# RK4 coupled oscillator recurrence feeding a routed expert feed-forward layer

A Trainium2 kernel in raw Bass, and a series of changes to it. Each change is traced through the code, then its result is given.

Thirty-two tiles of 128 tokens are processed, and every engine walks its own block: the vector and scalar engines integrate two RK4 steps per tile with a coupling product from the tensor engine, while the ten expert jobs of the preceding tile run between the stages. For each job `up_of` fills `ps_g` and `ps_u`, the scalar and vector engines form `hid`, `turn_of` transposes it into `ps_t`, the halves of `ht` are written, and `down_of` fills `ps_y`, which `evacuate` adds to `acc[par]`. `acc` is first the staging area for weights, then a pair of residual buffers that SP loads and stores by parity; Pool adds the bias to the drive buffers. Only explicit semaphores order the engines, and `at` turns a trip, tile and local index into the absolute count awaited.

## The inputs

The reference program's inputs, by name, type and shape:

~~~text
x: float32 [64, 64, 512]
cond_2048: float32 [64, 512]
L0_cond_coupling: float32 [512, 512]
L0_cond_bias: float32 [512]
L0_ffn_gate_w: float32 [8, 512]
L0_ffn_gate_bias: float32 [8]
L0_ffn_shared_gw: float32 [1408, 512]
L0_ffn_shared_dw: float32 [512, 704]
L0_ffn_up_w: float32 [8, 704, 512]
L0_ffn_down_w: float32 [8, 512, 352]
~~~

## The kernel

This version passes the check below.

~~~python
from contextlib import ExitStack
import numpy as np
import concourse.bass as bass
from concourse import mybir
F32 = mybir.dt.float32
F16 = mybir.dt.float16
ACT = mybir.ActivationFunctionType
ALU = mybir.AluOpType
AXIS = mybir.AxisListType
P = 128
B, T, N = 64, 64, 512
NC = N // P
E = 8
H = 352
NW = E + 2
TOK = P
STEPS = TOK // B
TILES = B * T // TOK
STAGES = 4
GS = STEPS * STAGES
UPC = 2 * H
UP = NC * UPC
HK = [(0, 128), (128, 128), (256, 96)]
DOWN = len(HK) * N
WC = UP + DOWN
DT = 0.01
EPS = 0.08
ALPHA = 0.7
BETA = 0.8
CLAMP = 20.0
SHIFT = ALPHA / BETA
SW = 2.0 ** 8
SX = 2.0 ** 11
ST = 2.0 ** 15
SH = 2.0 ** 4
STEP = [DT / 2, DT / 2, DT, DT / 6]
JOBS = NW
ORDER = [E, E + 1] + list(range(E))
AT_STAGE = [[0], [1], [2, 3], [4], [5], [6, 7], [8], [9]]
def at(it, per_tile, tile, local=0):
    if it is None:
        return per_tile * tile + local
    return it * (2 * per_tile) + (per_tile * tile + local)
def build(nc, drive, cond, rows, coupling, bias, gate, gate_bias, up, down, out):
    with ExitStack() as ctx:
        def sb(name, shape, dt=F32):
            return ctx.enter_context(nc.sbuf_tensor(name, shape, dt))
        def pb(name, shape, dt=F32):
            return ctx.enter_context(nc.psum_tensor(name, shape, dt))
        def sem(name):
            return ctx.enter_context(nc.semaphore(name))
        w = sb("w", [P, NW, 2, WC], F16)
        cw = sb("cw", [P, 2, NC, N], F16)
        gw = sb("gw", [P, 2, NC, E], F16)
        gb = sb("gb", [P, E])
        bias_sb = sb("bias_sb", [P, NC])
        q = [sb(f"q{i}", [P, NC, B]) for i in range(STAGES)]
        p = [sb(f"p{i}", [P, NC, B]) for i in range(STAGES)]
        base = sb("base", [P, NC, B])
        vel = sb("vel", [P, NC, B])
        ref = sb("ref", [P, NC, B])
        sq = sb("sq", [P, NC, B])
        tanh = sb("tanh", [P, NC, B])
        th = sb("th", [P, 2, NC, B], F16)
        drv = [sb(f"drv{i}", [P, NC, B]) for i in range(2)]
        qp = [sb(f"qp{i}", [P, 2, NC, TOK], F16) for i in range(2)]
        hid = sb("hid", [P, H])
        ht = sb("ht", [P, 2, len(HK), TOK], F16)
        acc = [sb(f"acc{i}", [P, N]) for i in range(2)]
        ident = sb("ident", [P, P])
        desc = sb("desc", [P, E])
        r = {k: sb("r_" + k, [P, E]) for k in ("sc", "z", "zt", "lo", "sel", "k1", "o1", "k2", "o2", "wt")}
        m = {k: sb("m_" + k, [P, 1]) for k in ("m1", "i1", "m2", "i2", "den", "rd")}
        ps_rk = pb("ps_rk", [P, NC, B])
        ps_g = pb("ps_g", [P, 512])
        ps_u = pb("ps_u", [P, 512])
        ps_t = pb("ps_t", [P, len(HK), P])
        ps_y = pb("ps_y", [P, N])
        ps_l = pb("ps_l", [P, 512])
        names = ("bias_rdy cond_in consts_in ident_rdy stage_in0 stage_in1 w_hi w_lo c_in "
                 "tanh_rdy th_rdy tl_rdy sq_rdy rk_mm cubic_rdy slope_rdy ref_rdy base_rdy next_raw q_rdy "
                 "v_rdy v_rdy2 p_rdy drv_in0 drv_in1 d_rdy d_used qsum_rdy psum_rdy qh_rdy qp_rdy "
                 "up_mm sg_rdy h_rdy ht_mm hth_rdy hts_rdy y_mm y_done lg_mm sc_rdy route route_rdy "
                 "acc_in0 acc_in1 out0 out1").split()
        s = {n: sem(n) for n in names}
        def stages(h):
            return [(i, i // STAGES, i % STAGES) for i in range(GS)]
        stage_buf = [acc[0], acc[1]]
        pieces = []
        for k in range(NC):
            pieces.append((coupling[:, k, :], P, N, cw[:, 0, k, :], cw[:, 1, k, :]))
        pieces.append((gate, P, NC * E, gw[:, 0, :, :].rearrange("p a b -> p (a b)"),
                       gw[:, 1, :, :].rearrange("p a b -> p (a b)")))
        for e in ORDER:
            for c in range(0, UP, N):
                n = min(N, UP - c)
                pieces.append((up[e, :, c:c + n], P, n, w[:, e, 0, c:c + n], w[:, e, 1, c:c + n]))
            for k, (h0, hn) in enumerate(HK):
                c = UP + k * N
                pieces.append((down[e, h0:h0 + hn, :], hn, N, w[0:hn, e, 0, c:c + N], w[0:hn, e, 1, c:c + N]))
        NP = len(pieces)
        block = ctx.enter_context(nc.Block())
        @block.sync
        def _(sp):
            sp.dma_start(q[0][:], cond).then_inc(s["cond_in"], 16)
            sp.dma_start(bias_sb[:], bias).then_inc(s["consts_in"], 16)
            sp.dma_start(gb[:], gate_bias.rearrange("(a n) -> a n", a=1).to_broadcast([P, E])).then_inc(s["consts_in"], 16)
            for t in range(2):
                sp.dma_start(drv[t][:], drive[t]).then_inc(s[f"drv_in{t}"], 16)
            for n, (src, pp, cols, _, _) in enumerate(pieces):
                if n >= 2:
                    sp.wait_ge(s["w_lo"], n - 1)
                sp.dma_start(stage_buf[n % 2][0:pp, 0:cols], src).then_inc(s[f"stage_in{n % 2}"], 16)
            sp.wait_ge(s["w_lo"], NP)
            def drives(it, tile):
                for st in range(STEPS):
                    sp.wait_ge(s["d_used"], at(it, STEPS, tile, st + 1))
                    t = at(it, STEPS, tile, st + 2)
                    src = drive[t] if it is None else drive[bass.ds(t, 1)].rearrange("o p c b -> (o p) c b")
                    sp.dma_start(drv[st][:], src).then_inc(s[f"drv_in{st}"], 16)
            def result_out(it, tile, par):
                sp.wait_ge(s["y_done"], at(it, JOBS, tile, JOBS))
                r0 = at(it, TOK, tile)
                dst = out[bass.ds(r0, TOK), :] if it is not None else out[r0:r0 + TOK, :]
                sp.dma_start(dst, acc[par][:]).then_inc(s[f"out{par}"], 16)
            def residual_in(it, tile, par, first=False):
                if not first:
                    sp.wait_ge(s[f"out{par}"], at(it, 8, tile - par))
                r0 = at(it, TOK, tile)
                src = rows[bass.ds(r0, TOK), :] if it is not None else rows[r0:r0 + TOK, :]
                sp.dma_start(acc[par][:], src).then_inc(s[f"acc_in{par}"], 16)
            residual_in(None, 0, 0, first=True)
            residual_in(None, 1, 1, first=True)
            drives(None, 0)
            with sp.Fori(0, TILES // 2 - 1) as it:
                for h in range(2):
                    drives(it, 1 + h)
                    result_out(it, h, h)
                    residual_in(it, h + 2, h)
            result_out(None, TILES - 2, 0)
            result_out(None, TILES - 1, 1)
            sp.wait_ge(s["out0"], 16 * TILES // 2)
            sp.wait_ge(s["out1"], 16 * TILES // 2)
        @block.gpsimd
        def _(pool):
            pool.memset(ident[:], 0.0).then_inc(s["ident_rdy"], 1)
            pool.wait_ge(s["ident_rdy"], 1)
            pool.affine_select(out=ident[:], in_=ident[:], compare_op=ALU.not_equal, fill=1.0, base=0,
                               pattern=[[-1, P]], channel_multiplier=1).then_inc(s["ident_rdy"], 1)
            for e in range(E):
                pool.memset(desc[:, e:e + 1], float(E - e)).then_inc(s["ident_rdy"], 1)
            pool.wait_ge(s["consts_in"], 32)
            pool.tensor_scalar(bias_sb[:], bias_sb[:], -SHIFT, None, ALU.add).then_inc(s["bias_rdy"], 1)
            pool.wait_ge(s["bias_rdy"], 1)
            def drives(it, tile):
                for st in range(STEPS):
                    pool.wait_ge(s[f"drv_in{st}"], at(it, 16, tile, 16))
                    pool.tensor_tensor(drv[st][:], drv[st][:],
                                       bias_sb[:].rearrange("p (c o) -> p c o", o=1).to_broadcast([P, NC, B]),
                                       ALU.add).then_inc(s["d_rdy"], 1)
            drives(None, 0)
            with pool.Fori(0, TILES // 2 - 1) as it:
                for h in range(2):
                    drives(it, 1 + h)
            drives(None, TILES - 1)
        @block.scalar
        def _(act):
            def tanh_of(it, tile, i, src):
                g = (GS, tile, i)
                act.wait_ge(s["q_rdy"], at(it, *g) + 1)
                act.activation(tanh[:], src[:], ACT.Tanh).then_inc(s["tanh_rdy"], 1)
                act.activation(sq[:], src[:], ACT.Square, scale=3.0 ** -0.5).then_inc(s["sq_rdy"], 1)
                act.wait_ge(s["tanh_rdy"], at(it, *g) + 1)
                act.activation(th[:, 0], tanh[:], ACT.Copy, scale=ST).then_inc(s["th_rdy"], 1)
            tanh_of(None, 0, 0, q[0])
            for n, (_, pp, cols, hi, _) in enumerate(pieces):
                act.wait_ge(s[f"stage_in{n % 2}"], 16 * (n // 2 + 1))
                act.activation(hi, stage_buf[n % 2][0:pp, 0:cols], ACT.Copy, scale=SW).then_inc(s["w_hi"], 1)
            def tile_part(it, tile, rk, jobs):
                for i, st, k in stages(0):
                    if rk:
                        tanh_of(it, tile, i + 1, q[(k + 1) % STAGES])
                        if k == STAGES - 1:
                            act.activation(qp[tile % 2][:, 0, :, st * B:(st + 1) * B], q[0][:], ACT.Copy,
                                           scale=SX).then_inc(s["qh_rdy"], 1)
                    if not jobs:
                        continue
                    for j in AT_STAGE[i]:
                        n = (JOBS, tile - 1, j)
                        act.wait_ge(s["up_mm"], at(it, *n) + 1)
                        act.activation(hid[:], ps_g[:, 0:H], ACT.Silu, scale=1.0 / (SW * SX)).then_inc(s["sg_rdy"], 1)
                        if j == 0:
                            act.wait_ge(s["lg_mm"], at(it, 1, tile - 1) + 1)
                            act.activation(r["z"][:], ps_l[:, 0:E], ACT.Copy, scale=1.0 / (SW * SX))
                            act.activation(r["zt"][:], ps_l[:, 0:E], ACT.Silu, scale=1.0 / (SW * SX))
                            act.activation(r["sc"][:], ps_l[:, 0:E], ACT.Tanh,
                                           scale=0.5 / (SW * SX)).then_inc(s["sc_rdy"], 1)
                        act.wait_ge(s["ht_mm"], at(it, *n) + 1)
                        act.activation(ht[:, 0, 0:2], ps_t[:, 0:2], ACT.Copy)
                        act.activation(ht[0:96, 0, 2], ps_t[0:96, 2], ACT.Copy).then_inc(s["hth_rdy"], 1)
            tile_part(None, 0, True, False)
            with act.Fori(0, TILES // 2 - 1) as it:
                for h in range(2):
                    tile_part(it, 1 + h, True, True)
            tile_part(None, TILES - 1, True, True)
            tile_part(None, TILES, False, True)
        @block.vector
        def _(dve):
            stt = dve.scalar_tensor_tensor
            dve.wait_ge(s["cond_in"], 16)
            dve.tensor_scalar(p[0][:], q[0][:], -SHIFT, None, ALU.add).then_inc(s["p_rdy"], 1)
            dve.tensor_scalar(q[0][:], q[0][:], 1.0, None, ALU.mult).then_inc(s["q_rdy"], 1)
            dve.wait_ge(s["th_rdy"], 1)
            stt(th[:, 1], tanh[:], ST, th[:, 0], ALU.mult, ALU.subtract).then_inc(s["tl_rdy"], 1)
            for n, (_, pp, cols, hi, lo) in enumerate(pieces):
                dve.wait_ge(s["w_hi"], n + 1)
                stt(lo, stage_buf[n % 2][0:pp, 0:cols], SW, hi, ALU.mult, ALU.subtract).then_inc(s["w_lo"], 1)
            def stage(it, tile, i, st, k):
                g = at(it, GS, tile, i)
                t = at(it, STEPS, tile, st)
                d = drv[st]
                last = k == STAGES - 1
                dve.wait_ge(s["sq_rdy"], g + 1)
                stt(base[:], sq[:], 1.0, q[k][:], ALU.subtract, ALU.mult).then_inc(s["cubic_rdy"], 1)
                if k == 0:
                    dve.wait_ge(s["d_rdy"], t + 1)
                    stt(ref[:], d[:], STEP[0], q[0][:], ALU.mult, ALU.add).then_inc(s["ref_rdy"], 1)
                if k == 2:
                    stt(ref[:], d[:], STEP[2], q[0][:], ALU.mult, ALU.add).then_inc(s["ref_rdy"], 1)
                    stt(q[1][:], q[2][:], 2.0, q[1][:], ALU.mult, ALU.add).then_inc(s["qsum_rdy"], 1)
                if last:
                    dve.tensor_scalar(ref[:], d[:], STEP[3], None, ALU.mult).then_inc(s["d_used"], 1)
                    dve.wait_ge(s["qsum_rdy"], 3 * t + 2)
                    dve.tensor_tensor(q[1][:], q[1][:], q[3][:], ALU.add).then_inc(s["qsum_rdy"], 1)
                dve.wait_ge(s["cubic_rdy"], g + 1)
                dve.wait_ge(s["p_rdy"], g + 1)
                dve.tensor_tensor(base[:], base[:], p[k][:], ALU.add).then_inc(s["slope_rdy"], 1)
                if k == 2:
                    dve.wait_ge(s["qsum_rdy"], 3 * t + 1)
                    dve.tensor_tensor(q[1][:], q[1][:], q[0][:], ALU.subtract).then_inc(s["qsum_rdy"], 1)
                if last:
                    dve.wait_ge(s["qsum_rdy"], 3 * t + 3)
                    dve.wait_ge(s["d_used"], t + 1)
                    stt(ref[:], q[1][:], 1.0 / 3.0, ref[:], ALU.mult, ALU.add).then_inc(s["ref_rdy"], 1)
                dve.wait_ge(s["slope_rdy"], g + 1)
                dve.wait_ge(s["ref_rdy"], 3 * t + {0: 1, 1: 1, 2: 2, 3: 3}[k])
                stt(base[:], base[:], -STEP[k], ref[:], ALU.mult, ALU.add).then_inc(s["base_rdy"], 1)
                dve.wait_ge(s["base_rdy"], g + 1)
                dve.wait_ge(s["rk_mm"], g + 1)
                if last:
                    stt(base[:], ps_rk[:], STEP[k] / (SW * ST), base[:], ALU.mult, ALU.add).then_inc(s["next_raw"], 1)
                else:
                    stt(q[k + 1][:], ps_rk[:], STEP[k] / (SW * ST), base[:], ALU.mult, ALU.add).then_inc(s["q_rdy"], 1)
                stt(vel[:], p[k][:], -BETA, q[k][:], ALU.mult, ALU.add).then_inc(s["v_rdy"], 1)
                if last:
                    dve.wait_ge(s["next_raw"], t + 1)
                    dve.tensor_scalar(q[0][:], base[:], -CLAMP, CLAMP, ALU.max, ALU.min).then_inc(s["q_rdy"], 1)
                if not last:
                    dve.wait_ge(s["v_rdy"], g + 1)
                    stt(p[k + 1][:], vel[:], STEP[k] * EPS, p[0][:], ALU.mult, ALU.add).then_inc(s["p_rdy"], 1)
                    if k == 1:
                        dve.wait_ge(s["p_rdy"], g + 2)
                        stt(p[1][:], p[2][:], 2.0, p[1][:], ALU.mult, ALU.add).then_inc(s["psum_rdy"], 1)
                    if k == 2:
                        dve.wait_ge(s["p_rdy"], g + 2)
                        dve.wait_ge(s["psum_rdy"], 4 * t + 1)
                        dve.tensor_tensor(p[1][:], p[1][:], p[3][:], ALU.add).then_inc(s["psum_rdy"], 1)
                else:
                    dve.wait_ge(s["psum_rdy"], 4 * t + 2)
                    dve.tensor_tensor(p[1][:], p[1][:], p[0][:], ALU.subtract).then_inc(s["psum_rdy"], 1)
                    dve.wait_ge(s["v_rdy"], g + 1)
                    dve.tensor_scalar(vel[:], vel[:], STEP[3] * EPS, None, ALU.mult).then_inc(s["v_rdy2"], 1)
                    dve.wait_ge(s["v_rdy2"], t + 1)
                    dve.wait_ge(s["psum_rdy"], 4 * t + 3)
                    stt(p[1][:], p[1][:], 1.0 / 3.0, vel[:], ALU.mult, ALU.add).then_inc(s["psum_rdy"], 1)
                    dve.wait_ge(s["psum_rdy"], 4 * t + 4)
                    dve.tensor_scalar(p[0][:], p[1][:], -CLAMP - SHIFT, CLAMP - SHIFT, ALU.max,
                                      ALU.min).then_inc(s["p_rdy"], 1)
                dve.wait_ge(s["th_rdy"], g + 2)
                stt(th[:, 1], tanh[:], ST, th[:, 0], ALU.mult, ALU.subtract).then_inc(s["tl_rdy"], 1)
                if last:
                    dve.wait_ge(s["qh_rdy"], t + 1)
                    cols = slice(st * B, (st + 1) * B)
                    stt(qp[tile % 2][:, 1, :, cols], q[0][:], SX, qp[tile % 2][:, 0, :, cols], ALU.mult,
                        ALU.subtract).then_inc(s["qp_rdy"], 1)
            def routing(it, tile):
                c = [0]
                R = 21
                def step(ins):
                    c[0] += 1
                    ins.then_inc(s["route"], 1)
                    dve.wait_ge(s["route"], at(it, R, tile, c[0]))
                dve.wait_ge(s["sc_rdy"], at(it, 1, tile) + 1)
                step(dve.tensor_scalar(r["lo"][:], r["z"][:], -1.0, None, ALU.min))
                step(dve.reciprocal(r["lo"][:], r["lo"][:]))
                step(dve.tensor_tensor(r["lo"][:], r["zt"][:], r["lo"][:], ALU.mult))
                step(stt(r["lo"][:], r["z"][:], -1.0, r["lo"][:], ALU.is_lt, ALU.mult))
                step(dve.tensor_scalar(r["sc"][:], r["sc"][:], 0.5, 0.5, ALU.mult, ALU.add))
                step(stt(r["sc"][:], r["z"][:], -1.0, r["sc"][:], ALU.is_ge, ALU.mult))
                step(dve.tensor_tensor(r["sc"][:], r["sc"][:], r["lo"][:], ALU.add))
                step(dve.tensor_tensor(r["sel"][:], r["sc"][:], gb[:], ALU.add))
                for a in (1, 2):
                    mx, key, idx, one = m[f"m{a}"], r[f"k{a}"], m[f"i{a}"], r[f"o{a}"]
                    step(dve.tensor_reduce(mx[:], r["sel"][:], AXIS.X, ALU.max))
                    step(stt(key[:], r["sel"][:], mx[:], desc[:], ALU.is_equal, ALU.mult))
                    step(dve.tensor_reduce(idx[:], key[:], AXIS.X, ALU.max))
                    step(dve.tensor_scalar(one[:], desc[:], idx[:], None, ALU.is_equal))
                    if a == 1:
                        step(stt(r["sel"][:], one[:], -1e30, r["sel"][:], ALU.mult, ALU.add))
                step(dve.tensor_tensor(r["o1"][:], r["o1"][:], r["o2"][:], ALU.add))
                step(dve.tensor_tensor(r["o1"][:], r["o1"][:], r["sc"][:], ALU.mult))
                step(dve.tensor_reduce(m["den"][:], r["o1"][:], AXIS.X, ALU.add))
                step(dve.reciprocal(m["rd"][:], m["den"][:]))
                assert c[0] == R
                dve.tensor_scalar(r["wt"][:], r["o1"][:], m["rd"][:], 1.0 / (SW * SH), ALU.mult,
                                  ALU.mult).then_inc(s["route_rdy"], 1)
            def evacuate(it, tile, j):
                par = tile % 2
                dve.wait_ge(s["y_mm"], at(it, JOBS, tile, j) + 1)
                if j == 0:
                    dve.wait_ge(s[f"acc_in{par}"], at(it, 8, tile - par) + 16)
                if j == 2:
                    dve.wait_ge(s["route_rdy"], at(it, 1, tile) + 1)
                scale = 1.0 / (SW * SH) if j < 2 else r["wt"][:, ORDER[j]:ORDER[j] + 1]
                if j:
                    dve.wait_ge(s["y_done"], at(it, JOBS, tile, j))
                stt(acc[par][:], ps_y[:], scale, acc[par][:], ALU.mult, ALU.add).then_inc(s["y_done"], 1)
            def tile_part(it, tile, rk, jobs, first=False):
                for i, st, k in stages(0):
                    if rk:
                        stage(it, tile, i, st, k)
                    if not jobs:
                        continue
                    for j in AT_STAGE[i]:
                        n = (JOBS, tile - 1, j)
                        dve.wait_ge(s["sg_rdy"], at(it, *n) + 1)
                        stt(hid[:], ps_u[:, 0:H], SH / (SW * SX), hid[:], ALU.mult, ALU.mult).then_inc(s["h_rdy"], 1)
                        if j == 0:
                            routing(it, tile - 1)
                        else:
                            evacuate(it, tile - 1, j - 1)
                        dve.wait_ge(s["hth_rdy"], at(it, *n) + 1)
                        dve.tensor_tensor(ht[:, 1, 0:2], ps_t[:, 0:2], ht[:, 0, 0:2], ALU.subtract)
                        dve.tensor_tensor(ht[0:96, 1, 2], ps_t[0:96, 2], ht[0:96, 0, 2],
                                          ALU.subtract).then_inc(s["hts_rdy"], 1)
                if jobs:
                    evacuate(it, tile - 1, JOBS - 1)
            tile_part(None, 0, True, False)
            with dve.Fori(0, TILES // 2 - 1) as it:
                for h in range(2):
                    tile_part(it, 1 + h, True, True)
            tile_part(None, TILES - 1, True, True)
            tile_part(None, TILES, False, True)
        @block.tensor
        def _(pe):
            mm = pe.matmul
            def chain(it, tile, i):
                pe.wait_ge(s["tl_rdy"], at(it, GS, tile, i) + 1)
                for o in range(NC):
                    for k in range(NC):
                        hi, lo = (cw[:, a, k, o * P:(o + 1) * P] for a in range(2))
                        mm(ps_rk[:, o], hi, th[:, 0, k], start=k == 0, stop=False)
                        mm(ps_rk[:, o], hi, th[:, 1, k], start=False, stop=False)
                        last = mm(ps_rk[:, o], lo, th[:, 0, k], start=False, stop=k == NC - 1)
                last.then_inc(s["rk_mm"], 1)
            def router(it, tile):
                x = qp[tile % 2]
                for k in range(NC):
                    mm(ps_l[:, 0:E], x[:, 0, k], gw[:, 0, k], start=k == 0, stop=False)
                    mm(ps_l[:, 0:E], x[:, 0, k], gw[:, 1, k], start=False, stop=False)
                    last = mm(ps_l[:, 0:E], x[:, 1, k], gw[:, 0, k], start=False, stop=k == NC - 1)
                last.then_inc(s["lg_mm"], 1)
            def up_of(it, tile, j):
                x, e = qp[tile % 2], ORDER[j]
                if j == 0:
                    pe.wait_ge(s["qp_rdy"], at(it, STEPS, tile) + STEPS)
                    router(it, tile)
                for k in range(NC):
                    for a, b in ((0, 0), (0, 1), (1, 0)):
                        for half, ps in enumerate((ps_g, ps_u)):
                            c = k * UPC + half * H
                            last = mm(ps[:, 0:H], x[:, a, k], w[:, e, b, c:c + H],
                                      start=k == 0 and a == b, stop=k == NC - 1 and a == 1)
                last.then_inc(s["up_mm"], 1)
            def down_of(it, tile, j):
                e = ORDER[j]
                pe.wait_ge(s["hts_rdy"], at(it, JOBS, tile, j) + 1)
                for k, (_, hn) in enumerate(HK):
                    for a, b in ((0, 0), (0, 1), (1, 0)):
                        c = UP + k * N
                        last = mm(ps_y[:], ht[0:hn, a, k], w[0:hn, e, b, c:c + N],
                                  start=k == 0 and a == b, stop=k == len(HK) - 1 and a == 1)
                last.then_inc(s["y_mm"], 1)
            def turn_of(it, tile, j):
                pe.wait_ge(s["h_rdy"], at(it, JOBS, tile, j) + 1)
                for k, (h0, hn) in enumerate(HK):
                    last = pe.transpose(ps_t[0:hn, k], hid[:, h0:h0 + hn], ident[:])
                last.then_inc(s["ht_mm"], 1)
            def tile_part(it, tile, rk, jobs):
                for i in range(GS):
                    if rk:
                        chain(it, tile, i)
                    if not jobs:
                        continue
                    for j in AT_STAGE[i]:
                        up_of(it, tile - 1, j)
                        if j:
                            down_of(it, tile - 1, j - 1)
                        turn_of(it, tile - 1, j)
                if jobs:
                    down_of(it, tile - 1, JOBS - 1)
            pe.wait_ge(s["ident_rdy"], 2 + E)
            pe.wait_ge(s["w_lo"], NP)
            tile_part(None, 0, True, False)
            with pe.Fori(0, TILES // 2 - 1) as it:
                for h in range(2):
                    tile_part(it, 1 + h, True, True)
            tile_part(None, TILES - 1, True, True)
            tile_part(None, TILES, False, True)
def kernel(x, cond_2048, L0_cond_coupling, L0_cond_bias, L0_ffn_gate_w, L0_ffn_gate_bias, L0_ffn_shared_gw,
           L0_ffn_shared_dw, L0_ffn_up_w, L0_ffn_down_w):
    import concourse.bacc as _bacc
    from concourse.bass_utils import run_bass_kernel_spmd as _run
    def split(a, n):
        return np.ascontiguousarray(a.reshape(n, P, -1).transpose(1, 0, 2))
    x, cond_2048 = np.asarray(x), np.asarray(cond_2048)
    xt = x.transpose(1, 0, 2)
    sg, sd = np.asarray(L0_ffn_shared_gw), np.asarray(L0_ffn_shared_dw)
    ups = [np.asarray(u) for u in np.asarray(L0_ffn_up_w)]
    downs = [np.asarray(d) for d in np.asarray(L0_ffn_down_w)]
    for i in range(2):
        part = slice(i * H, (i + 1) * H)
        ups.append(np.concatenate([sg[2 * H:][part], sg[:2 * H][part]]))
        downs.append(sd[:, part])
    arrays = {
        "in_drive": np.ascontiguousarray(xt.reshape(T, B, NC, P).transpose(0, 3, 2, 1)),
        "in_cond": np.ascontiguousarray(cond_2048.reshape(B, NC, P).transpose(2, 1, 0)),
        "in_rows": np.ascontiguousarray(xt.reshape(T * B, N)),
        "in_coupling": split(np.asarray(L0_cond_coupling).T, NC),
        "in_bias": np.ascontiguousarray(np.asarray(L0_cond_bias).reshape(NC, P).T),
        "in_gate": split(np.asarray(L0_ffn_gate_w).T, NC).reshape(P, NC * E),
        "in_gate_bias": np.ascontiguousarray(np.asarray(L0_ffn_gate_bias)),
        "in_up": np.stack([split(u.T, NC).reshape(P, UP) for u in ups]),
        "in_down": np.stack([np.ascontiguousarray(d.T) for d in downs]),
    }
    nc = _bacc.Bacc("TRN2", target_bir_lowering=False, num_devices=1)
    aps = [nc.dram_tensor(n, a.shape, F32, kind="ExternalInput").ap() for n, a in arrays.items()]
    out = nc.dram_tensor("result", (T * B, N), F32, kind="ExternalOutput").ap()
    build(nc, *aps, out)
    r = _run(nc, [arrays], core_ids=[0])
    return np.ascontiguousarray(r.results[0]["result"].reshape(T, B, N).transpose(1, 0, 2))
~~~

## The check

Each version is built for the chip and then run in the instruction-level simulator with its race detector on. The run must end, and the outputs must be finite and agree with the reference within bounds. A version can fail by a data race (a PSUM bank conflict among them), a semaphore race, a deadlock, NaN or inf, wrong values, a read of memory that it has not written, or a refusal by the build. The simulator fills memory that was never written with NaN and refuses most reads of bytes that still belong to an earlier tile.

## Change 1, to the kernel above

~~~diff
--- before.py
+++ after.py
@@ -188,6 +188,7 @@
                     for j in AT_STAGE[i]:
                         n = (JOBS, tile - 1, j)
                         act.wait_ge(s["up_mm"], at(it, *n) + 1)
+                        act.wait_ge(s["ht_mm"], at(it, *n))
                         act.activation(hid[:], ps_g[:, 0:H], ACT.Silu, scale=1.0 / (SW * SX)).then_inc(s["sg_rdy"], 1)
                         if j == 0:
                             act.wait_ge(s["lg_mm"], at(it, 1, tile - 1) + 1)
@@ -322,8 +323,7 @@
                 if j == 2:
                     dve.wait_ge(s["route_rdy"], at(it, 1, tile) + 1)
                 scale = 1.0 / (SW * SH) if j < 2 else r["wt"][:, ORDER[j]:ORDER[j] + 1]
-                if j:
-                    dve.wait_ge(s["y_done"], at(it, JOBS, tile, j))
+                dve.wait_ge(s["y_done"], at(it, JOBS, tile, j))
                 stt(acc[par][:], ps_y[:], scale, acc[par][:], ALU.mult, ALU.add).then_inc(s["y_done"], 1)
             def tile_part(it, tile, rk, jobs, first=False):
                 for i, st, k in stages(0):
@@ -365,6 +365,7 @@
                 last.then_inc(s["rk_mm"], 1)
             def router(it, tile):
                 x = qp[tile % 2]
+                pe.wait_ge(s["route_rdy"], at(it, 1, tile))
                 for k in range(NC):
                     mm(ps_l[:, 0:E], x[:, 0, k], gw[:, 0, k], start=k == 0, stop=False)
                     mm(ps_l[:, 0:E], x[:, 0, k], gw[:, 1, k], start=False, stop=False)
@@ -385,6 +386,7 @@
             def down_of(it, tile, j):
                 e = ORDER[j]
                 pe.wait_ge(s["hts_rdy"], at(it, JOBS, tile, j) + 1)
+                pe.wait_ge(s["y_done"], at(it, JOBS, tile, j))
                 for k, (_, hn) in enumerate(HK):
                     for a, b in ((0, 0), (0, 1), (1, 0)):
                         c = UP + k * N
~~~

The change adds waits on `ht_mm` before the Silu into `hid`, on `route_rdy` in `router` and on `y_done` in `down_of`, and makes the `y_done` wait in `evacuate` unconditional. Two things are to be checked: whether every `y_done` count that `down_of` awaits is reached without needing that same matmul, and whether the `route_rdy` count in `router` is signalled by the preceding tile's `routing`.

`evacuate` adds one to `y_done` per job, ten per tile, and `down_of(it, tile, j)` awaits 10 * tile + j, the evacuations before its own job. The last of these, for job j - 1, stands in the vector block ahead of the `hts_rdy` increment of job j, and it awaits `y_mm` at 10 * tile + j, which the product of job j - 1 supplies. For j = 0 it is the closing `evacuate` of the preceding tile's ten. No awaited count needs the held matmul. In `evacuate` itself, j = 0 awaits 10 * tile, all raised by earlier instructions of the same block.

`routing` increments `route_rdy` once per tile, so `at(it, 1, tile)` counts tiles 0 to tile - 1, and tile 0 awaits zero. The preceding tile's `routing` waits for `sc_rdy`, which follows `lg_mm` from that tile's own `router`. The count arrives without the held `router`.

The scalar wait asks for `ht_mm` at n. `turn_of` of job n - 1 precedes `up_of` of job n, whose `up_mm` is already awaited there.

Verdict: it passes the check.

Result: the version passed the check.

## Change 2, on top of change 1

~~~diff
--- before.py
+++ after.py
@@ -188,7 +188,6 @@
                     for j in AT_STAGE[i]:
                         n = (JOBS, tile - 1, j)
                         act.wait_ge(s["up_mm"], at(it, *n) + 1)
-                        act.wait_ge(s["ht_mm"], at(it, *n))
                         act.activation(hid[:], ps_g[:, 0:H], ACT.Silu, scale=1.0 / (SW * SX)).then_inc(s["sg_rdy"], 1)
                         if j == 0:
                             act.wait_ge(s["lg_mm"], at(it, 1, tile - 1) + 1)
@@ -365,7 +364,6 @@
                 last.then_inc(s["rk_mm"], 1)
             def router(it, tile):
                 x = qp[tile % 2]
-                pe.wait_ge(s["route_rdy"], at(it, 1, tile))
                 for k in range(NC):
                     mm(ps_l[:, 0:E], x[:, 0, k], gw[:, 0, k], start=k == 0, stop=False)
                     mm(ps_l[:, 0:E], x[:, 0, k], gw[:, 1, k], start=False, stop=False)
@@ -386,7 +384,6 @@
             def down_of(it, tile, j):
                 e = ORDER[j]
                 pe.wait_ge(s["hts_rdy"], at(it, JOBS, tile, j) + 1)
-                pe.wait_ge(s["y_done"], at(it, JOBS, tile, j))
                 for k, (_, hn) in enumerate(HK):
                     for a, b in ((0, 0), (0, 1), (1, 0)):
                         c = UP + k * N
~~~

The change removes the `ht_mm` wait before the Silu, the `route_rdy` wait in `router` and the `y_done` wait in `down_of`, leaving the unconditional `y_done` wait in `evacuate`. Two things are to be checked: whether `hts_rdy` alone orders each `down_of` after the `evacuate` that last read `ps_y`, and whether `up_mm` alone orders the write of `hid` after the transposes that read it.

For job j the vector block issues `evacuate` of job j - 1, then waits for `hth_rdy`, then writes the low half of `ht` and increments `hts_rdy`. `down_of` of job j awaits exactly that increment. For j = 0 the earlier reader of `ps_y` is the last `evacuate` of the preceding tile, issued at the end of the previous `tile_part`. The Trainium skill, page "PSUM — Partial Sum Buffer", makes the vector queue a strict FIFO, so the read of `ps_y` precedes the signal in every case.

In each job the tensor block runs `up_of`, then, if `j` is not 0, `down_of` of the previous job, then `turn_of`. The transposes of job n - 1 thus stand before `up_of` of job n, and the same page has matmuls complete in program order. `up_mm` at n + 1 therefore covers the earlier reads of `hid`.

For `ps_l`, the scalar engine reads it before the `hth_rdy` increment of job 0. That leads to `hts_rdy`, which `down_of` of job 0 awaits long before the next tile's `router`.

Verdict: it passes the check.

Result: the version passed the check.

## Change 3, on top of change 1

~~~diff
--- before.py
+++ after.py
@@ -197,6 +197,7 @@
                             act.activation(r["sc"][:], ps_l[:, 0:E], ACT.Tanh,
                                            scale=0.5 / (SW * SX)).then_inc(s["sc_rdy"], 1)
                         act.wait_ge(s["ht_mm"], at(it, *n) + 1)
+                        act.wait_ge(s["y_mm"], at(it, *n))
                         act.activation(ht[:, 0, 0:2], ps_t[:, 0:2], ACT.Copy)
                         act.activation(ht[0:96, 0, 2], ps_t[0:96, 2], ACT.Copy).then_inc(s["hth_rdy"], 1)
             tile_part(None, 0, True, False)
@@ -323,7 +324,8 @@
                 if j == 2:
                     dve.wait_ge(s["route_rdy"], at(it, 1, tile) + 1)
                 scale = 1.0 / (SW * SH) if j < 2 else r["wt"][:, ORDER[j]:ORDER[j] + 1]
-                dve.wait_ge(s["y_done"], at(it, JOBS, tile, j))
+                if j:
+                    dve.wait_ge(s["y_done"], at(it, JOBS, tile, j))
                 stt(acc[par][:], ps_y[:], scale, acc[par][:], ALU.mult, ALU.add).then_inc(s["y_done"], 1)
             def tile_part(it, tile, rk, jobs, first=False):
                 for i, st, k in stages(0):
~~~

The change adds a scalar-engine wait on `y_mm` before the copies from `ps_t` into `ht`, and makes the `y_done` wait in `evacuate` conditional on `j` again. Two things are to be checked: whether the awaited `y_mm` count is reached by a `down_of` that does not depend on those copies, and whether `evacuate` at `j == 0` is ordered after earlier accesses to `acc[par]`.

With n = 10 * (tile - 1) + j, the scalar engine now awaits `y_mm` at n, the products of all jobs before j. The tensor block issues `down_of` of job j - 1 before `turn_of` of job j, and the line just above awaits `ht_mm` at n + 1. The Trainium skill, page "TensorE: Matmul & The Clock Gate", has matmuls complete in program order, so that earlier wait already implies n products. `down_of` of job j - 1 awaits `hts_rdy` at n and `y_done` at n - 1, both from jobs before j. For j = 0 the last product closes the previous `tile_part`. The held copies feed none of these.

At j = 0 `evacuate` still awaits `acc_in{par}` at 8 * (tile - par) + 16, which is 16 for every load of that parity through this tile. That load is issued after `out{par}` shows the previous store finished, and the store awaited all ten `y_done` of its tile. The first two loads follow `sp.wait_ge(s["w_lo"], NP)`, after staging has read both buffers. Every earlier access to `acc[par]` is ordered.

Verdict: it passes the check.

Result: the version passed the check.

## Change 4, on top of change 1

~~~diff
--- before.py
+++ after.py
@@ -125,7 +125,7 @@
                 sp.dma_start(dst, acc[par][:]).then_inc(s[f"out{par}"], 16)
             def residual_in(it, tile, par, first=False):
                 if not first:
-                    sp.wait_ge(s[f"out{par}"], at(it, 8, tile - par))
+                    sp.wait_ge(s[f"out{par}"], at(it, 8, tile))
                 r0 = at(it, TOK, tile)
                 src = rows[bass.ds(r0, TOK), :] if it is not None else rows[r0:r0 + TOK, :]
                 sp.dma_start(acc[par][:], src).then_inc(s[f"acc_in{par}"], 16)
@@ -197,6 +197,7 @@
                             act.activation(r["sc"][:], ps_l[:, 0:E], ACT.Tanh,
                                            scale=0.5 / (SW * SX)).then_inc(s["sc_rdy"], 1)
                         act.wait_ge(s["ht_mm"], at(it, *n) + 1)
+                        act.wait_ge(s["y_mm"], at(it, *n))
                         act.activation(ht[:, 0, 0:2], ps_t[:, 0:2], ACT.Copy)
                         act.activation(ht[0:96, 0, 2], ps_t[0:96, 2], ACT.Copy).then_inc(s["hth_rdy"], 1)
             tile_part(None, 0, True, False)
~~~

The change computes the `out{par}` threshold in `residual_in` from `tile` instead of `tile - par`, and adds a scalar-engine wait on `y_mm` before `ht` is written. Two things are to be checked: whether the `y_mm` count awaited for each job is reached before that job's `ht` is needed, and whether the `out{par}` count awaited for each parity is reached by stores already issued.

The scalar wait asks for `y_mm` at 10 * (tile - 1) + j, the products of the jobs before j. In the tensor block `down_of` of job j - 1 stands before `turn_of` of job j, whose `ht_mm` is awaited one line earlier. The waits in that `down_of` are on `hts_rdy` and `y_done` of earlier jobs, so the count is reached before `ht` of job j is written.

SP calls `residual_in(it, h + 2, h)` after `result_out(it, h, h)`, which adds 16 to `out{h}`. In trip `it` each parity has it + 1 stores, or 16 * it + 16. The new threshold is 16 * it + 8 * (h + 2): for h = 0 that is 16 * it + 16 and is met, but for h = 1 it is 16 * it + 24.

In the first trip SP therefore holds `out1` at 16 and awaits 24. The next store on `out1` is `result_out(it, 1, 1)` of the second trip, later in SP's own block. SP waits for itself. Pool then lacks the fifth `drv_in0` load, at 80, and the vector engine parks for `d_rdy` at 9.

Verdict: it deadlocks.

Result: the version deadlocked.

~~~text
DeadlockException: Deadlock detected!
simulate(): machine quiescent with 17 timeline(s) still parked — deadlock:
  Core 0: SP waits for an instruction of its own.
  The program has branches, so an instruction said to be still to come may never run.
  Core 0: SP is stuck at I-6147 (FusedRegOps, just before kernel.py:131): out1 (Sem146) is 16 and must be >= 24. 
~~~

## Change 5, to the kernel above

~~~diff
--- before.py
+++ after.py
@@ -125,7 +125,7 @@
                 sp.dma_start(dst, acc[par][:]).then_inc(s[f"out{par}"], 16)
             def residual_in(it, tile, par, first=False):
                 if not first:
-                    sp.wait_ge(s[f"out{par}"], at(it, 8, tile - par))
+                    sp.wait_ge(s[f"out{par}"], at(it, 8, tile))
                 r0 = at(it, TOK, tile)
                 src = rows[bass.ds(r0, TOK), :] if it is not None else rows[r0:r0 + TOK, :]
                 sp.dma_start(acc[par][:], src).then_inc(s[f"acc_in{par}"], 16)
~~~

The change computes the threshold of the `out{par}` wait in `residual_in` from `tile` instead of `tile - par`. Two things are to be checked: whether for both parities the stores that `result_out` has issued by then bring `out{par}` to the threshold, and whether the wait holds the load into `acc[par]` until the store from that buffer has finished.

Inside SP's loop each half runs `drives(it, 1 + h)`, `result_out(it, h, h)` and `residual_in(it, h + 2, h)`. One store per trip adds 16 to each `out{par}`, so at the wait of trip `it` the stores issued give 16 * it + 16. The threshold is now `at(it, 8, tile)` with tile = h + 2, that is 16 * it + 8 * (h + 2). Parity 0 gets 16 * it + 16, which its stores reach. Parity 1 gets 16 * it + 24, which is 8 more than the issued stores can give.

For parity 0 the count equals all issued stores, so the load into `acc[0]` stays behind the finished store. For parity 1 the load into `acc[1]` behind this wait is never issued.

In the first trip SP stands with `out1` at 16 against 24. The next store that raises `out1` is the second trip's `result_out(it, 1, 1)`, and SP must pass this wait to issue it. No other engine increments `out1`. Pool then waits for `drv_in0` at 80 with 64 loaded, the vector engine waits for `d_rdy` at 9 with 8, and the kernel deadlocks.

Verdict: it deadlocks.

Result: the version deadlocked.

~~~text
DeadlockException: Deadlock detected!
simulate(): machine quiescent with 17 timeline(s) still parked — deadlock:
  Core 0: SP waits for an instruction of its own.
  The program has branches, so an instruction said to be still to come may never run.
  Core 0: SP is stuck at I-6015 (FusedRegOps, just before kernel.py:131): out1 (Sem146) is 16 and must be >= 24. 
~~~

## Change 6, to the kernel above

~~~diff
--- before.py
+++ after.py
@@ -188,6 +188,7 @@
                     for j in AT_STAGE[i]:
                         n = (JOBS, tile - 1, j)
                         act.wait_ge(s["up_mm"], at(it, *n) + 1)
+                        act.wait_ge(s["ht_mm"], at(it, *n))
                         act.activation(hid[:], ps_g[:, 0:H], ACT.Silu, scale=1.0 / (SW * SX)).then_inc(s["sg_rdy"], 1)
                         if j == 0:
                             act.wait_ge(s["lg_mm"], at(it, 1, tile - 1) + 1)
@@ -196,6 +197,7 @@
                             act.activation(r["sc"][:], ps_l[:, 0:E], ACT.Tanh,
                                            scale=0.5 / (SW * SX)).then_inc(s["sc_rdy"], 1)
                         act.wait_ge(s["ht_mm"], at(it, *n) + 1)
+                        act.wait_ge(s["y_mm"], at(it, *n))
                         act.activation(ht[:, 0, 0:2], ps_t[:, 0:2], ACT.Copy)
                         act.activation(ht[0:96, 0, 2], ps_t[0:96, 2], ACT.Copy).then_inc(s["hth_rdy"], 1)
             tile_part(None, 0, True, False)
@@ -210,6 +212,8 @@
             dve.wait_ge(s["cond_in"], 16)
             dve.tensor_scalar(p[0][:], q[0][:], -SHIFT, None, ALU.add).then_inc(s["p_rdy"], 1)
             dve.tensor_scalar(q[0][:], q[0][:], 1.0, None, ALU.mult).then_inc(s["q_rdy"], 1)
+            dve.wait_ge(s["consts_in"], 32)
+            dve.tensor_scalar(bias_sb[:], bias_sb[:], -SHIFT, None, ALU.add)
             dve.wait_ge(s["th_rdy"], 1)
             stt(th[:, 1], tanh[:], ST, th[:, 0], ALU.mult, ALU.subtract).then_inc(s["tl_rdy"], 1)
             for n, (_, pp, cols, hi, lo) in enumerate(pieces):
~~~

The change adds scalar-engine waits on `ht_mm` before `hid` is written and on `y_mm` before `ht` is written, and a vector-engine instruction adding `-SHIFT` to `bias_sb` after a `consts_in` wait. Two things are to be checked: whether `bias_sb` is updated exactly once and in order with gpsimd's accesses, and whether the `ht_mm` and `y_mm` counts are reached without waiting on the scalar engine's held work.

`bias_sb` is loaded by SP, and `consts_in` at 32 covers that load for both engines that await it. Pool updates it in place with `pool.tensor_scalar(bias_sb[:], bias_sb[:], -SHIFT, None, ALU.add)`, reached through `ident_rdy`, which Pool raises itself, and `consts_in`, which SP raises. The new vector instruction writes the same 128 x 4 elements after the same count and has no `then_inc`. Pool's read of `bias_sb` is therefore ordered after SP's load but not after the vector engine's write: a data race in the setup part of both blocks. The second fault, `SHIFT` subtracted by both instructions, would appear only in finished outputs, so the race is met first.

The scalar waits ask for `ht_mm` and `y_mm` at n, the transposes and products of jobs before n. The tensor block issues `turn_of` of job n - 1 before `up_of` of job n, and `down_of` of job n - 1 before `turn_of` of job n. The neighbouring waits on `up_mm` and `ht_mm` at n + 1 already imply both counts, so these waits hold up nothing. The unordered accesses to `bias_sb` decide.

Verdict: it fails with a data race.

Result: the version failed with a data race.

~~~text
RaceCondition: Single-core race (core 0)
READ(bias_sb) without proper synchronization with prior op WRITE(bias_sb) which is DVE instruction #3, but this READ is only synchronized with DVE instructions through #0.
Prior Instruction I-1146 : DVE TensorScalarPtr wait:S[consts_in]>=32 out=[dt.float32@bias_sb_set:[[4, 128], [1, 4]]] in=[dt.float32@bias_sb_set:[[4, 128], [1, 4]], -0.8749999999999999] op0=AluOpType.add reverse0=False op1=AluOpType.bypass reverse1=False apply_transpose=False is_tensor_scalar_addr=False is_scalar_tensor_tensor=False is_tensor_tensor_scan=False negate_second_output=False 
[cut]
~~~
